# A change to a kernel

A Trainium2 kernel in raw Bass. Each change is traced through the code before it is run; then its result is given, and at the end why.

## The inputs

From the reference program:

~~~python
kernel_name = 'mk_vit_tower_d4_tok_img1024_r4_b042b9'
~~~

The reference program's inputs, by name, type and shape:

~~~text
x: float32 [16, 3, 112, 112]
L0_tok_W1: float32 [768, 256]
L0_tok_b1: float32 [256]
L0_tok_W2: float32 [256, 256]
L0_tok_b2: float32 [256]
L0_attn_Wq: float32 [512, 256]
L0_attn_Wkv_down: float32 [64, 256]
L0_attn_Wk_up: float32 [512, 64]
L0_attn_Wv_up: float32 [512, 64]
L0_attn_Wo: float32 [256, 512]
L0_ffn_Wg: float32 [256, 8]
L0_ffn_Ws1: float32 [256, 512]
L0_ffn_Ws3: float32 [256, 512]
L0_ffn_Ws2: float32 [512, 256]
L0_ffn_We1: float32 [8, 256, 512]
L0_ffn_We3: float32 [8, 256, 512]
L0_ffn_We2: float32 [8, 512, 256]
L1_attn_W1_q: float32 [64, 256]
L1_attn_W2_q: float32 [64, 256]
L1_attn_W1_k: float32 [64, 256]
L1_attn_W2_k: float32 [64, 256]
L1_attn_W_v: float32 [256, 256]
L1_attn_b_v: float32 [256]
L1_attn_W_out: float32 [256, 256]
L1_attn_b_out: float32 [256]
L1_ffn_w1: float32 [1024, 256]
L1_ffn_b1: float32 [1024]
L1_ffn_w2: float32 [256, 1024]
L1_ffn_b2: float32 [256]
L2_attn_Wq: float32 [256, 256]
L2_attn_bq: float32 [256]
L2_attn_Wk: float32 [256, 256]
L2_attn_bk: float32 [256]
L2_attn_Wv: float32 [256, 256]
L2_attn_bv: float32 [256]
L2_attn_Wo: float32 [256, 256]
L2_attn_bo: float32 [256]
L2_attn_conv_w: float32 [16, 16, 3]
L2_attn_conv_b: float32 [16]
L2_ffn_q_proj_w: float32 [128, 256]
L2_ffn_router_w: float32 [48, 128]
L2_ffn_aux_keys: float32 [1024, 128]
L2_ffn_aux_values: float32 [1024, 256]
L2_ffn_reliability_mask: float32 [1024]
L2_ffn_unc_w1: float32 [64, 256]
L2_ffn_unc_b1: float32 [64]
L2_ffn_unc_w2: float32 [1, 64]
L2_ffn_unc_b2: float32 [1]
L2_ffn_gate_w1: float32 []
L2_ffn_gate_bias: float32 []
L3_attn_Wq: float32 [256, 256]
L3_attn_Wk: float32 [256, 256]
L3_attn_Wv: float32 [256, 256]
L3_attn_Wo: float32 [256, 256]
L3_ffn_W_r: float32 [256, 256]
L3_ffn_W_k: float32 [256, 256]
L3_ffn_W_v: float32 [256, 256]
L3_ffn_mu_r: float32 [256]
L3_ffn_mu_k: float32 [256]
~~~

## The kernel

This version passes the check below. Parts that the changes do not touch are left out, as marked.

~~~python
from contextlib import ExitStack
from itertools import zip_longest
import numpy as np
import concourse.bass as bass
from concourse import mybir
ALU = mybir.AluOpType
ACT = mybir.ActivationFunctionType
AX = mybir.AxisListType
F32 = mybir.dt.float32
F16 = mybir.dt.float16
F8 = mybir.dt.float8e4
BF = mybir.dt.bfloat16
U32 = mybir.dt.uint32
P = 128
IMAGES = 16
TOK = 49
SLOT = 64
PAIR = 2
TILES = IMAGES // PAIR
LANES = 2
STEPS = TILES // LANES
# ... lines 22 to 26 left out
HEADS = 16
HD = D // HEADS
HPC = P // HD
HPAIRS = HEADS // 2
VW = HD + 1
BIG_HEADS = 8
BIG_HD = 64
BIG_D = BIG_HEADS * BIG_HD
BIG_C = BIG_D // P
# ... lines 36 to 39 left out
EXPERTS = 8
# ... lines 41 to 44 left out
GRAIN = P
SIDES = P // GRAIN
SLOT_TILES = (2 * IMAGES * TOK + EXPERTS * (GRAIN - 1)) // GRAIN * GRAIN // P
# ... lines 48 to 52 left out
LINES = 6
# ... lines 54 to 64 left out
SLOTS = 1024
# ... lines 66 to 69 left out
def done(i, lane):
    return i * LANES + (lane + 1)
# ... lines 72 to 75 left out
def spread(ap, axis, n):
    out = ap.unsqueeze(axis)
    shape = list(out.shape)
    shape[axis] = n
    return out.broadcast_to(shape)
# ... lines 81 to 85 left out
    def done(self, i, lane):
        return i * LANES + (self.base + lane + 1)
class Own:
    def __init__(self, sem):
        self.sem, self.n = sem, 0
class Chain:
    def __init__(self, eng, own):
        self.eng, self.own = eng, own
    def add(self, ins):
        self.own.n += 1
        ins.then_inc(self.own.sem, 1)
        return self.own.n
    def wait(self, n):
        self.eng.wait_ge(self.own.sem, n)
    def link(self, ins):
        self.wait(self.add(ins))
def lanes(i):
    return range(LANES) if i is not None else ()
# ... lines 104 to 111 left out
def build(nc, a, out):
    with ExitStack() as ctx:
        def sb(name, shape, dt=F32):
            return ctx.enter_context(nc.sbuf_tensor(name, shape, dt))
        def sem(name):
            return ctx.enter_context(nc.semaphore(name))
        ps = ctx.enter_context(nc.psum_tensor("ps", [P, 8, 512], F32))
        def bank(lane, k):
            return ps[:, 4 * lane + k, :]
        def banks(lane, k, n):
            return ps[:, 4 * lane + k:4 * lane + k + n, :]
# ... lines 123 to 162 left out
        ident = load("gate", "ident")
# ... lines 164 to 180 left out
        causal = load("gate", "causal")
# ... lines 182 to 196 left out
        for c in range(DC):
            loads["conv"].append((taps[c * SLOT:(c + 1) * SLOT].rearrange("p o s -> p (o s)"),
                                  a["taps"][c * HPC:(c + 1) * HPC].unsqueeze(0).broadcast_to([KWIN, HPC, HEADS * 3])))
# ... lines 200 to 221 left out
        loaded = {g: sem("loaded_" + g) for g in loads}
        def need(eng, group):
            eng.wait_ge(loaded[group], 16 * len(loads[group]))
        h = sb("h", [P, TILES, D])
        stat = sb("stat", [P, LANES, nc.vector.BN_STATS_DIM])
# ... lines 227 to 232 stand in the diff
        credit = sb("credit", [P, 1])
        spare_late = sb("spare_late", [P, LANES])
        spare_act = sb("spare_act", [P, LANES])
        xn = sb("xn", [P, LANES, D])
        xT = sb("xT", [P, LANES, DC, P])
        vbd = sb("vbd", [P, LANES, PAIR, HPAIRS, 2, VW])
        smax = sb("smax", [P, LANES, HEADS])
        rden = sb("rden", [P, LANES, HEADS])
        on = sb("on", [P, LANES, BIG_D])
        oT = sb("oT", [P, LANES, BIG_C, P])
        y = sb("y", [P, LANES, D])
        padded_words = 3300
        padded = sb("padded", [P, padded_words])
        arena_words = 13600
        arena = sb("arena", [P, arena_words])
# ... lines 248 to 256 left out
        shifted = cut.take([P, LANES, DC * PAIR, SLOT + 1])
        zeros = cut.take([P, HALF])
        zeroed = sem("zeroed")
        ones_set = sem("ones_set")
        stored = sem("stored")
# ... lines 262 to 274 left out
        norm_sems = {k: sem("norm_" + k) for k in ("stats", "veps", "rstd", "xn", "xT_psum", "xT")}
        NORMS = ("big", "experts", "lines", "quant", "conv", "memory", "rope", "mix")
        attention_sems = {k: sem("small_" + k) for k in (
# ... lines 278 to 280 left out
        room_sems = {"room": sem("room")}
        ROOMS = ("big", "lines", "quant", "conv", "memory", "rope", "mix")
        early, late_part = Own(sem("dve_early")), Own(sem("dve_late"))
        own_pool = Own(sem("pool_own"))
        def all_read(dve, room, steps=STEPS):
            dve.wait_ge(room["room"], room.base + LANES * steps + LANES)
        def norm_stats(dve, s, chain, i, src=h, into=None):
            into = meanvar if into is None else into
            for l in range(LANES):
                n = chain.add(nc.vector.bn_stats(stat[:, l], src[:, tile_of(i, l)] if src is h else src[:, l]))
            chain.wait(n)
            nc.vector.memset(spare[:], 0.0)
            for l in range(LANES):
                nc.vector.bn_aggr(into[:, l], stat[:, l]).then_inc(s["stats"], 1)
        def norm_power(pool, s, i, lane):
            pool.wait_ge(s["stats"], s.done(i, lane))
            nc.gpsimd.tensor_tensor(rstd[:, lane, 0:1], meanvar[:, lane, 1:2], eps[:, 0:1],
                                    ALU.add).then_inc(s["veps"], 1)
            pool.wait_ge(s["veps"], s.done(i, lane))
            nc.gpsimd.tensor_tensor(rstd[:, lane, 1:2], rstd[:, lane, 0:1], half_power[:, 0:1],
                                    ALU.pow).then_inc(s["rstd"], 1)
        def norm_apply(dve, s, i, lane, into=None):
            dve.wait_ge(s["rstd"], s.done(i, lane))
            nc.vector.tensor_scalar(xn[:, lane] if into is None else into[:, tile_of(i, lane)], h[:, tile_of(i, lane)], meanvar[:, lane, 0:1],
                                    rstd[:, lane, 1:2], ALU.subtract, ALU.mult).then_inc(s["xn"], 1)
        def norm_start(dve, s, chain, nxt, into=None):
# ... lines 307 to 310 left out
            if nxt is not None and nxt + 1 < STEPS:
                norm_stats(dve, s, chain, nxt + 1)
        def norm_finish(dve, s, nxt, into=None):
            if nxt is not None and nxt + 1 < STEPS:
                for l in range(LANES):
                    if into is None:
                        dve.wait_ge(s["xT_psum"], s.done(nxt, l))
                    norm_apply(dve, s, nxt + 1, l, into)
        def norm_powers(pool, s, i):
            for n in ((0, 1) if i == 0 else (i + 1,)):
                if n < STEPS:
                    for l in range(LANES):
                        norm_power(pool, s, n, l)
        def norm_turn(pe, s, i, lane, kept=None):
            pe.wait_ge(s["xn"], s.done(i, lane))
            x = xn[:, lane] if kept is None else kept[:, tile_of(i, lane)]
            for c in range(DC):
                mm = pe.transpose(bank(lane, 0)[:, c * P:(c + 1) * P], x[:, c * P:(c + 1) * P], ident[:])
# ... lines 329 to 346 left out
        def softmax_shift(dve, s, chain, sc, probs, i, lane):
            chain.link(nc.vector.tensor_reduce(smax[:, lane], sc, AX.X, ALU.max))
# ... lines 349 to 359 stand in the diff
            for q in range(HPAIRS):
                mm = pe.transpose(bank(lane, 2 + q // 4)[:, (q % 4) * P:(q % 4 + 1) * P],
                                  flat[:, q * P:(q + 1) * P], ident[:])
            mm.then_inc(s["pT_psum"], 1)
        def probs_keep(act, s, pT, i, lane):
            act.wait_ge(s["pT_psum"], s.done(i, lane))
            nc.scalar.copy(pT[:, lane].rearrange("p (g q) t -> p g (q t)", g=2), banks(lane, 2, 2)
                           ).then_inc(s["pT"], 1)
        def weigh(pe, s, pT, i, lane):
            pe.wait_ge(s["pT"], s.done(i, lane))
            pe.wait_ge(s["v"], s.done(i, lane))
            for q in range(HPAIRS):
                for b in range(PAIR):
                    mm = pe.matmul(bank(lane, 2)[SLOT * b:SLOT * (b + 1), q * 2 * VW:(q + 1) * 2 * VW],
                                   pT[:, lane, q, SLOT * b:SLOT * (b + 1)],
# ... lines 375 to 377 left out
        def normalise(dve, s, chain, bias, i, lane):
# ... lines 379 to 382 left out
            ins = nc.vector.tensor_tensor(dst, o[:, :, 0:HD], spread(rden[:, lane], 2, HD), ALU.mult)
# ... lines 384 to 387 left out
        def heads_turn(pe, s, i, lane):
            pe.wait_ge(s["on"], s.done(i, lane))
            for c in range(DC):
                mm = pe.transpose(bank(lane, 3)[:, c * P:(c + 1) * P], on[:, lane, c * P:(c + 1) * P],
                                  ident[:])
# ... lines 393 to 397 left out
        def project_out(pe, s, w, i, lane, k=2):
# ... lines 399 to 403 left out
        def residual(dve, s, room, chain, bias, i, lane, k=2):
# ... lines 405 to 410 left out
            nc.vector.tensor_tensor(h[:, n], h[:, n], src, ALU.add).then_inc(room["room"], 1)
# ... lines 412 to 414 left out
        common_in, expert_in, x_cleared = sem("common_in"), sem("expert_in"), sem("x_cleared")
# ... lines 416 to 421 left out
        def tokens_stage():
# ... lines 423 to 428 left out
            chunk_in = [sem(f"tok_chunk{g}") for g in range(PC // GROUP)]
            patches_in, hid_clear = sem("patches_in"), sem("tok_hid_clear")
            u_psum, hid_ready, y_psum, y_out = sem("tok_u"), sem("tok_hid"), sem("tok_y"), sem("tok_y_out")
# ... lines 432 to 496 left out
                nc.gpsimd.memset(credit[:], 0.0).then_inc(room_sems["room"], LANES)
            return dict(sync=sync, tensor=tensor, scalar=scalar, vector=vector, gpsimd=gpsimd, hid=(hid, hid_clear))
        def big_stage():
# ... lines 500 to 505 left out
            probs = cut.take([P, LANES, BIG_HEADS, SLOT])
            pT = cut.take([P, LANES, BIG_C, P])
            s = Shared(norm_sems, NORMS.index("big"))
            room = Shared(room_sems, ROOMS.index("big"))
            e = {k: sem("big_" + k) for k in (
# ... lines 511 to 516 left out
            def tensor(pe, before):
# ... lines 518 to 534 left out
                def steps(nxt, cur):
# ... lines 536 to 538 left out
                    for l in lanes(cur):
# ... lines 540 to 549 left out
                        mm.then_inc(e["scores"], 1)
# ... lines 551 to 579 left out
                    for l in lanes(cur):
                        pe.wait_ge(e["probs"], done(cur, l))
# ... lines 582 to 587 left out
                    for l in lanes(cur):
                        pe.wait_ge(e["pT"], done(cur, l))
# ... lines 590 to 605 left out
            def scalar(act, before):
# ... lines 607 to 612 left out
                def steps(nxt, cur):
# ... lines 614 to 623 left out
                    for l in lanes(cur):
                        act.wait_ge(e["shifted"], done(cur, l))
                        nc.scalar.activation(probs[:, l, :, 0:TOK], probs[:, l, :, 0:TOK], ACT.Exp,
                                             scale=float(BIG_HD) ** -0.5).then_inc(e["exps"], 1)
# ... lines 628 to 634 left out
                    for l in lanes(cur):
                        act.wait_ge(e["pT_psum"], done(cur, l))
                        nc.scalar.copy(pT[:, l], bank(l, 2).rearrange("p (q t) -> p q t", q=BIG_C)
                                       ).then_inc(e["pT"], 1)
# ... lines 639 to 644 left out
            def vector(dve, before):
# ... lines 646 to 651 left out
                first, second = Chain(dve, early), Chain(dve, late_part)
                def steps(nxt, cur):
# ... lines 654 to 657 left out
                    for l in lanes(cur):
                        dve.wait_ge(e["scores"], done(cur, l))
                        sc = banks(l, 2, 2)[:, :, 0:BIG_C * TOK].rearrange("p g (m k) -> p g m k", m=BIG_C)
                        mx = smax[:, l, 0:BIG_HEADS].rearrange("p (g m) -> p g m", g=2)
                        second.link(nc.vector.tensor_reduce(mx, sc, AX.X, ALU.max))
                        nc.vector.tensor_tensor(probs[:, l, :, 0:TOK].rearrange("p (m g) k -> p g m k", g=2), sc,
                                                spread(mx, 3, TOK), ALU.subtract).then_inc(e["shifted"], 1)
                    for l in lanes(cur):
# ... lines 666 to 669 left out
                        nc.vector.tensor_tensor(probs[:, l, :, 0:TOK], probs[:, l, :, 0:TOK], spread(rd, 2, TOK), ALU.mult
                                                ).then_inc(e["probs"], 1)
# ... lines 672 to 698 left out
        routed = {}
        def experts_stage():
# ... lines 701 to 709 left out
            both = cut.take([P, TILES + 1, EXPERTS], BF)
            earlier16 = cut.take([P, P], BF)
            ones16 = cut.take([P, P], BF)
# ... lines 713 to 722 left out
            slot_out = sb("slot_out", [P, 2, TILES], U32)[:]
# ... lines 724 to 727 left out
            share = sb("share", [P, 2, TILES])[:]
# ... lines 729 to 739 left out
            s = Shared(norm_sems, NORMS.index("experts"))
            e = {k: sem("moe_" + k) for k in (
                "logit_psum", "gates", "tables", "both", "rank", "slots", "owner",
# ... lines 743 to 749 stand in the diff
                with eng.Fori(0, STEPS - 1) as i:
                    through(front(i + 1, i))
            def in_half(ap, half):
# ... lines 753 to 755 left out
            def sync(sp):
                sp.wait_ge(room_sems["room"], TILES + LANES)
                for x in range(EXPERTS - 2, EXPERTS):
                    load_expert(sp, expert(x), x, expert_in)
                def fetch(i):
# ... lines 761 to 764 left out
                for i in range(AHEAD - 1):
                    fetch(i)
                sp.wait_ge(e["up"], UNITS)
                load_group(sp, "lines")
                for i in range(SLOT_TILES):
                    if i + AHEAD - 1 < SLOT_TILES:
# ... lines 771 to 777 stand in the diff
            def tensor(pe, before):
                need(pe, "gate")
# ... lines 780 to 794 left out
                for i in range(1, STEPS):
# ... lines 796 to 802 left out
                for t in range(TILES):
                    mm = pe.matmul(ps[:, 2, (t + 1) * EXPERTS:n].rearrange("p (t x) -> p t x", x=EXPERTS),
                                   ones16, spread(both[:, t], 1, TILES - t), start=False, stop=(t == TILES - 1))
# ... lines 806 to 915 left out
            def vector(dve, before):
                need(dve, "gate")
                first, second = Chain(dve, early), Chain(dve, late_part)
                def steps(nxt, cur):
# ... lines 920 to 925 left out
                    if cur is not None:
                        second.wait(late_part.n)
# ... lines 928 to 930 left out
                    if nxt is None:
                        second.wait(last)
# ... lines 933 to 956 left out
                chain.link(nc.vector.tensor_tensor(filled, spread(counts, 2, MOST), spread(grains[:, 0:MOST], 1, EXPERTS),
                                                   ALU.is_gt))
                chain.link(nc.vector.tensor_reduce(left, filled, AX.X, ALU.add))
                chain.link(nc.vector.tensor_scalar(sizes, left, float(GRAIN), None, ALU.mult))
                chain.link(nc.vector.tensor_tensor(before_it, spread(sizes, 1, EXPERTS), below[:], ALU.mult))
                chain.link(nc.vector.tensor_reduce(begin, before_it, AX.X, ALU.add))
                chain.link(nc.vector.tensor_tensor(base, ps[:, 2, 0:TILES * EXPERTS].rearrange("p (t x) -> p t x", x=EXPERTS),
                                                   spread(begin, 1, TILES), ALU.add))
                chain.link(nc.vector.tensor_tensor(picked, chosen, spread(base, 1, 2), ALU.mult))
                chain.link(nc.vector.tensor_reduce(slot, picked, AX.X, ALU.add))
# ... lines 967 to 969 left out
                chain.link(nc.vector.tensor_tensor(passed, spread(grains[0:1], 2, EXPERTS), spread(end[0:1], 1, GRAINS),
                                                   ALU.is_ge))
                chain.link(nc.vector.tensor_reduce(owner, passed, AX.X, ALU.add))
                nc.vector.tensor_scalar(owner_index, owner, float(EXPERTS - 1), None, ALU.min).then_inc(e["owner"], 1)
                for unit in range(UNITS):
                    gate_common(unit)
                def add_common(t, tiles):
                    dve.wait_ge(e["y_psum"], tiles + t + 1)
                    nc.vector.scalar_tensor_tensor(out=h[:, t], in0=ps[:, free[t], 0:D], scalar=1.0 / 3.0, in1=h[:, t],
# ... lines 979 to 981 left out
                for i in range(SLOT_TILES + 2):
                    if i < SLOT_TILES:
# ... lines 984 to 986 left out
                    if i >= 2:
                        n = i - 2
                        dve.wait_ge(e["y_psum"], EARLY + n + 1)
                        if n >= LANES:
                            dve.wait_ge(y_out[n % LANES], 16 * (n // LANES))
# ... lines 992 to 997 stand in the diff
                for i in range(STEPS):
                    norm_powers(pool, s, i)
                nc.gpsimd.tensor_copy(earlier16, earlier_rows[:]).then_inc(e["tables"], 1)
                nc.gpsimd.memset(ones16, 1.0).then_inc(e["tables"], 1)
# ... lines 1002 to 1007 stand in the diff
                    for k in range(2):
                        nc.gpsimd.indirect_dma_start(x_slots[:], bass.IndirectOffsetOnAxis(ap=slot_in[:, k, t:t + 1], axis=0),
                                                     kept[:, t], None).then_inc(e["sent"], 16)
                for k in range(LANES):
                    pool.wait_ge(y_out[k], 16 * SLOT_TILES // LANES)
# ... lines 1013 to 1028 left out
            routed["fetch"], routed["add"] = fetch_back, add_back
            return dict(sync=sync, tensor=tensor, scalar=scalar, vector=vector, gpsimd=gpsimd)
        second_words = LANES * (HEADS * (KPAD + SLOT) + HPAIRS * P)
        def small_buffers():
            cut = Carver(arena, arena_words)
            v = {
                "scores": cut.take([P, LANES, HEADS, KPAD]),
                "probs": cut.take([P, LANES, HEADS, SLOT]),
                "pT": cut.take([P, LANES, HPAIRS, P]),
                "kbd": cut.take([P, LANES, DC * PAIR * HPC * KPAD]),
                "qkT": cut.take([P, LANES, 2 * DC, P]),
            }
            v["qT"] = v["qkT"][:, :, 0:DC]
            v["kT"] = v["qkT"][:, :, DC:]
# ... lines 1043 to 1049 stand in the diff
            squares = cut.take([P, LANES, 2 * HEADS, LINES])
            norms = cut.take([P, LANES, 2 * HEADS])
            s = Shared(norm_sems, NORMS.index("lines"))
            t = Shared(attention_sems, ATTENTIONS.index("lines"))
            room = Shared(room_sems, ROOMS.index("lines"))
            e = {k: sem("line_" + k) for k in ("qk", "norm", "minors", "clamped", "scale", "lines",
                                               "lT_psum", "kT")}
            def kbd(lane):
                return v["kbd"][0:LC, lane, 0:PAIR * HEADS * TOK].rearrange(
                    "p (b h k) -> p b h k", b=PAIR, h=HEADS)
            def tensor(pe, before):
# ... lines 1061 to 1076 stand in the diff
                    yield
                    for l in lanes(nxt):
                        norm_turn(pe, s, nxt, l)
# ... lines 1080 to 1092 left out
                    for l in lanes(cur):
                        probs_turn(pe, t, probs[:, l], cur, l)
                    for l in lanes(cur):
                        weigh(pe, t, pT, cur, l)
# ... lines 1097 to 1099 left out
                    for l in lanes(nxt):
                        pe.wait_ge(e["lines"], done(nxt, l))
                        for g in range(2):
                            mm = pe.transpose(bank(l, 1)[0:LC, g * P:(g + 1) * P],
                                              lines[:, l, g * HEADS:(g + 1) * HEADS].rearrange("p h c -> p (h c)"),
                                              ident[:])
# ... lines 1106 to 1110 left out
                return rounds(pe, steps, before)
            def scalar(act, before):
                need(act, "lines")
# ... lines 1114 to 1125 stand in the diff
                    for l in lanes(nxt):
                        act.wait_ge(e["clamped"], done(nxt, l))
                        nc.scalar.activation(norms[:, l], norms[:, l], ACT.Sqrt).then_inc(e["scale"], 1)
# ... lines 1129 to 1137 left out
                    for l in lanes(nxt):
                        values_keep(act, t, nxt, cur, l)
                return rounds(act, steps, before)
# ... lines 1141 to 1170 stand in the diff
                        first.link(nc.vector.tensor_tensor(squares[:, l], lines[:, l], lines[:, l], ALU.mult))
                        nc.vector.tensor_reduce(norms[:, l], squares[:, l], AX.X, ALU.add).then_inc(e["norm"], 1)
                        dve.wait_ge(e["norm"], done(nxt, l))
                        first.link(nc.vector.tensor_scalar(norms[:, l], norms[:, l], 1e-24, None, ALU.max))
                        nc.vector.reciprocal(norms[:, l], norms[:, l]).then_inc(e["clamped"], 1)
                    yield
                    for l in lanes(cur):
                        normalise(dve, t, second, bv1, cur, l)
                    yield
                    for l in lanes(nxt):
                        dve.wait_ge(e["scale"], done(nxt, l))
                        first.add(nc.vector.tensor_tensor(squares[:, l, HEADS:], lines[:, l, HEADS:, ::-1],
                                                          spread(norms[:, l, HEADS:], 2, LINES), ALU.mult))
                        first.link(nc.vector.tensor_tensor(lines[:, l, 0:HEADS], lines[:, l, 0:HEADS],
                                                           spread(norms[:, l, 0:HEADS], 2, LINES), ALU.mult))
# ... lines 1186 to 1198 stand in the diff
            def gpsimd(pool):
                need(pool, "lines")
                chain = Chain(pool, own_pool)
                routed["fetch"](pool, 0)
# ... lines 1203 to 1209 stand in the diff
                        chain.link(nc.gpsimd.tensor_tensor(outer[:, l], spread(p[:, 0], 3, 4), spread(p[:, 1], 2, 4),
                                                           ALU.mult))
                        o = outer[:, l]
                        at = 0
                        for r in range(3):
                            ins = nc.gpsimd.tensor_tensor(lines[:, l, :, at:at + 3 - r], o[:, :, r, r + 1:4],
                                                          o[:, :, r + 1:4, r], ALU.subtract)
                            at += 3 - r
# ... lines 1218 to 1230 stand in the diff
            w8 = cut.take([P, QC, D], F8)
            b16 = cut.take([P, D], F16)
            y16 = cut.take([P, LANES, D], F16)
            s = Shared(norm_sems, NORMS.index("quant"))
            room = Shared(room_sems, ROOMS.index("quant"))
            e = {k: sem("quant_" + k) for k in ("up", "h_lo", "h_hi", "w8", "y_psum")}
# ... lines 1237 to 1284 left out
            def vector(dve, before):
                need(dve, "quant")
                first, second = Chain(dve, early), Chain(dve, late_part)
# ... lines 1288 to 1334 left out
        def conv_stage():
            v, cut = small_buffers()
            scores, probs, pT = v["scores"], v["probs"], v["pT"]
# ... lines 1338 to 1343 left out
            e = {k: sem("conv_" + k) for k in ("clear", "band", "qT", "kpad",
                                               "raw_psum", "raw")}
            def kbd(lane, c):
                n = PAIR * HPC * KPAD
                return v["kbd"][:, lane, c * n:(c + 1) * n].rearrange("p (b k h) -> p b k h", b=PAIR, h=HPC)
            def tensor(pe, before):
                need(pe, "conv")
                def steps(nxt, cur):
                    for l in lanes(cur):
# ... lines 1353 to 1362 left out
                        mm.then_inc(t["scores"], 1)
# ... lines 1364 to 1392 left out
                    for l in lanes(nxt):
                        pe.wait_ge(t["kbd_lo"], t.done(nxt, l))
                        pe.wait_ge(t["kbd_hi"], t.done(nxt, l))
# ... lines 1396 to 1434 left out
            def block_keys(eng, i, l, c, name):
                eng.wait_ge(e["kpad"], after(i))
                (nc.vector if name == "kbd_lo" else nc.gpsimd).tensor_tensor(
                    kbd(l, c), spread(kpad[:, l, c], 3, HPC), spread(spread(head_mask[:], 1, KPAD), 1, PAIR),
                    ALU.mult).then_inc(t[name], 1)
            def vector(dve, before):
# ... lines 1441 to 1449 left out
                first, second = Chain(dve, early), Chain(dve, late_part)
                def steps(nxt, cur):
# ... lines 1452 to 1455 left out
                    for l in lanes(cur):
                        dve.wait_ge(t["scores"], t.done(cur, l))
# ... lines 1458 to 1463 left out
                        second.wait(n)
# ... lines 1465 to 1503 left out
        def memory_stage():
            cut = Carver(arena, arena_words)
            scores = cut.take([P, LANES, SLOTS])
# ... lines 1507 to 1522 left out
            e = {k: sem("mem_" + k) for k in (
# ... lines 1524 to 1535 left out
            def tensor(pe, before):
# ... lines 1537 to 1551 left out
                def steps(a, b, c):
# ... lines 1553 to 1559 left out
                    for l in lanes(b):
# ... lines 1561 to 1569 left out
                        mm.then_inc(e["scores"], 1)
# ... lines 1571 to 1604 left out
            def scalar(act, before):
# ... lines 1606 to 1609 left out
                def steps(a, b, c):
                    if a == 0:
                        act.wait_ge(e["rk_psum"], 1)
                        nc.scalar.mul(rkT[0:RDP].rearrange("p (g n) -> p g n", g=2), banks(0, 0, 2)[0:RDP],
                                      float(RD) ** -0.5).then_inc(e["rk"], 1)
# ... lines 1615 to 1636 left out
            def vector(dve, before):
                need(dve, "memory")
                first, second = Chain(dve, early), Chain(dve, late_part)
# ... lines 1640 to 1654 left out
                def steps(a, b, c):
# ... lines 1656 to 1660 left out
                    for l in lanes(b):
                        dve.wait_ge(e["scores"], done(b, l))
                        scored = banks(l, 2, 2).rearrange("p g n -> p (g n)")
                        nc.vector.memset(spare_late[:, l:l + 1], 0.0)
                        n = second.add(nc.vector.max(top[:, l], scored))
                        second.wait(n)
                        second.add(nc.vector.tensor_scalar(lowest[:, l:l + 1], top[:, l, 0:1], -1.0, None, ALU.mult))
                        nc.vector.match_replace(rest[:, l], top[:, l], scored, MASKED).then_inc(e["rest"], 1)
                    yield
                    if a == 0:
# ... lines 1671 to 1673 left out
                        first.wait(early.n)
# ... lines 1675 to 1697 left out
                    if a is not None and a + 1 < STEPS:
# ... lines 1699 to 1701 left out
                        first.wait(early.n)
                    if a == STEPS - 1:
                        first.wait(early.n)
# ... lines 1705 to 1708 left out
                chain.link(nc.vector.tensor_tensor(doubt, doubt, spread(uw2[:], 1, TILES), ALU.mult))
                nc.vector.tensor_reduce(learned, doubt, AX.X, ALU.add).then_inc(e["learned"], 1)
                dve.wait_ge(e["mean"], 1)
                chain.link(nc.vector.tensor_reduce(mean, bank(0, 0)[:, 0:TILES], AX.X, ALU.add))
# ... lines 1713 to 1739 left out
            def gpsimd(pool):
                for i in range(STEPS):
                    norm_powers(pool, s, i)
                    for l in range(LANES):
                        pool.wait_ge(s["xn"], s.done(i, l))
                        nc.gpsimd.tensor_tensor(h[:, tile_of(i, l)], h[:, tile_of(i, l)], xn[:, l], ALU.add
                                                ).then_inc(e["added"], 1)
# ... lines 1747 to 1753 stand in the diff
            t = Shared(attention_sems, ATTENTIONS.index("rope"))
            room = Shared(room_sems, ROOMS.index("rope"))
            e = {k: sem("rope_" + k) for k in ("turned", "qkT_psum", "kT")}
            def kbd(lane, c):
                n = PAIR * HPC * TOK
                return v["kbd"][:, lane, c * n:(c + 1) * n].rearrange("p (b h k) -> p b h k", b=PAIR, h=HPC)
            def tensor(pe, before):
# ... lines 1761 to 1775 stand in the diff
                    yield
                    for l in lanes(nxt):
                        norm_turn(pe, s, nxt, l)
# ... lines 1779 to 1792 left out
                    for l in lanes(cur):
                        probs_turn(pe, t, probs[:, l], cur, l)
                    for l in lanes(cur):
                        weigh(pe, t, pT, cur, l)
# ... lines 1797 to 1803 left out
                    for l in lanes(nxt):
                        pe.wait_ge(e["turned"], done(nxt, l))
                        for k in range(2 * DC):
                            mm = pe.transpose(bank(l, 1)[:, k * P:(k + 1) * P], turned[:, l, k * P:(k + 1) * P], ident[:])
# ... lines 1808 to 1813 left out
            def scalar(act, before):
                need(act, "rope")
                def steps(nxt, cur):
# ... lines 1817 to 1819 left out
                    for l in lanes(cur):
                        softmax_exp(act, t, probs[:, l, :, 0:TOK], float(HD) ** -0.5, cur, l)
                    for l in lanes(cur):
                        probs_keep(act, t, pT, cur, l)
# ... lines 1824 to 1835 left out
            def block_keys(eng, i, l, c, name):
                eng.wait_ge(e["kT"], done(i, l))
                (nc.vector if name == "kbd_lo" else nc.gpsimd).tensor_tensor(
                    kbd(l, c), spread(images(v["kT"][:, l, c]), 2, HPC),
                    spread(spread(head_mask[:], 2, TOK), 1, PAIR), ALU.mult).then_inc(t[name], 1)
            def vector(dve, before):
                need(dve, "rope")
                clear_probs(dve, probs)
                first, second = Chain(dve, early), Chain(dve, late_part)
                def steps(nxt, cur):
                    if nxt is None:
                        all_read(dve, room, steps=STEPS - 1)
                    norm_start(dve, s, first, nxt)
# ... lines 1849 to 1860 stand in the diff
                        qk = bank(l, 1).rearrange("p (h d) -> p h d", d=HD)
                        first.add(nc.vector.tensor_tensor(turned[:, l].rearrange("p (h d) -> p h d", d=HD), qk,
                                                          spread(rcos[:], 1, 2 * HEADS), ALU.mult))
                        pairs = bank(l, 1).rearrange("p (h d j) -> p h d j", d=HD // 2, j=2)
                        first.link(nc.vector.tensor_tensor(
                            swapped[:, l].rearrange("p (h d j) -> p h d j", d=HD // 2, j=2), pairs[:, :, :, ::-1],
                            spread(rsin[:].rearrange("p (d j) -> p d j", j=2), 1, 2 * HEADS), ALU.mult))
# ... lines 1868 to 1870 left out
                    for l in lanes(cur):
                        normalise(dve, t, second, None, cur, l)
                    yield
                    for l in lanes(nxt):
                        block_keys(dve, nxt, l, 0, "kbd_lo")
                    yield
                    norm_finish(dve, s, nxt)
                    for l in lanes(cur):
                        residual(dve, t, room, second, None, cur, l, 1)
# ... lines 1880 to 1882 left out
            def gpsimd(pool):
                need(pool, "rope")
                for i in range(STEPS):
                    norm_powers(pool, s, i)
                    for l in range(LANES):
                        block_keys(pool, i, l, 1, "kbd_hi")
            return dict(tensor=tensor, scalar=scalar, vector=vector, gpsimd=gpsimd)
        def mix_stage():
# ... lines 1891 to 1902 left out
            e = {k: sem("mix_" + k) for k in ("shifted", "r", "k", "r_psum", "k_psum", "opened", "kact",
# ... lines 1904 to 1949 left out
            def scalar(act, before):
                def steps(nxt, cur):
                    for l in lanes(nxt):
                        act.wait_ge(s["xT_psum"], s.done(nxt, l))
                        nc.scalar.copy(shifted[:, l, :, 1:], bank(l, 0)[:, 0:D].rearrange("p (q t) -> p q t", t=SLOT)
                                       ).then_inc(e["shifted"], 1)
# ... lines 1956 to 1968 left out
            def vector(dve, before):
# ... lines 1970 to 1973 left out
                first = Chain(dve, early)
                def steps(nxt, cur):
# ... lines 1976 to 1978 left out
                    for l in lanes(nxt):
                        dve.wait_ge(e["shifted"], done(nxt, l))
# ... lines 1981 to 2041 left out
def lay_out(x):
# ... lines 2043 to 2060 left out
    causal = np.zeros((P, TOK), f)
# ... lines 2062 to 2136 left out
~~~

## The check

Each version is built for the chip and then run in the instruction-level simulator with its race detector on. The run must end, and the outputs must be finite and agree with the reference within bounds. A version can fail by a data race, a semaphore race, a deadlock, NaN or inf, wrong values, a read of memory that it has not written, or a refusal by the build. The simulator fills memory that was never written with NaN and refuses most reads of bytes that still belong to an earlier tile.

## Change 1, to the kernel above

~~~diff
--- before.py
+++ after.py
@@ -227,6 +227,9 @@
         meanvar = sb("meanvar", [P, LANES, 2])
         rstd = sb("rstd", [P, LANES, 2])
         half_power = sb("half_power", [P, 1])
+        ident16 = sb("ident16", [P, P], BF)
+        causal16 = sb("causal16", [P, HPC, TOK], BF)
+        masks = sem("masks")
         eps = sb("eps", [P, 1])
         one = sb("one", [P, 1])
         spare = sb("spare", [P, LANES])
@@ -349,11 +352,20 @@
             nc.vector.tensor_tensor(probs, sc, spread(smax[:, lane], 2, TOK),
                                     ALU.subtract).then_inc(s["shifted"], 1)
         def softmax_exp(act, s, probs, scale, i, lane):
-            act.wait_ge(s["shifted"], s.done(i, lane))
+            act.wait_ge(s["shifted"], s.done(i, lane) - TILES)
             nc.scalar.activation(probs, probs, ACT.Exp, scale=scale).then_inc(s["probs"], 1)
         def clear_probs(dve, probs):
             chain = Chain(dve, early)
             chain.link(nc.vector.memset(probs, 0.0))
+        def put_mask(pe, lane):
+            pe.wait_ge(masks, 2)
+            for g in range(2):
+                pe.matmul(bank(lane, 2 + g)[:, 0:HPC * TOK], ident16[:], causal16[:].rearrange("p h k -> p (h k)"),
+                          start=True, stop=False)
+        def scored(lane):
+            return banks(lane, 2, 2)[:, :, 0:HPC * TOK].rearrange("p g (h k) -> p g h k", h=HPC)
+        def by_group(ap):
+            return ap.rearrange("p (g h) k -> p g h k", g=2)
         def probs_turn(pe, s, probs, i, lane):
             pe.wait_ge(s["probs"], s.done(i, lane))
             flat = probs.rearrange("p h k -> p (h k)")
@@ -743,7 +755,7 @@
                 "sent", "xg_psum", "xgT", "up", "silu", "made", "madeT_psum", "madeT", "y_psum", "y")}
             xg_in = [sem(f"moe_xg_in{k}") for k in range(AHEAD)]
             y_out = [sem(f"moe_y_out{k}") for k in range(LANES)]
-            free = (1, 2, 3, 4, 5, 6, 7, 0)
+            free = (1, 0, 4, 2, 3, 5, 6, 7)
             got = [sem(f"moe_got{i}") for i in range(STEPS)]
             def opening(eng, front, before):
                 through(zip_longest(before, front(0, None)))
@@ -771,7 +783,7 @@
                         fetch(i + AHEAD - 1)
                     sp.wait_ge(e["y"], EARLY + i + 1)
                     sp.dma_start(y_slots[i * P:(i + 1) * P], y[:, i % LANES]).then_inc(y_out[i % LANES], 16)
-                for i in range(2):
+                for i in range(3):
                     sp.wait_ge(got[i], 16 * 2 * LANES)
                 for g in LATE:
                     load_group(sp, g)
@@ -992,6 +1004,9 @@
                         nc.vector.tensor_copy(y[:, n % LANES], ps[:, 1, 0:D]).then_inc(e["y"], 1)
                 for t in range(EARLY, TILES):
                     add_common(t, SLOT_TILES)
+                    if t == TILES - 3:
+                        dve.wait_ge(e["y"], SLOT_TILES + t + 1)
+                        routed["add"](dve, chain, 0)
                 dve.wait_ge(e["y"], SLOT_TILES + TILES)
             def gpsimd(pool):
                 need(pool, "gate")
@@ -1002,6 +1017,8 @@
                 nc.gpsimd.memset(both[:, TILES], 0.0).then_inc(e["tables"], 1)
                 pads = hidden.rearrange("p f t (b s) -> p (f t b) s", b=PAIR)[:, :, TOK:SLOT]
                 nc.gpsimd.memset(pads, 0.0).then_inc(e["tables"], 1)
+                nc.gpsimd.tensor_copy(ident16[:], ident[:]).then_inc(masks, 1)
+                nc.gpsimd.tensor_copy(causal16[:], spread(causal[:], 1, HPC)).then_inc(masks, 1)
                 pool.wait_ge(e["slots"], 2)
                 pool.wait_ge(x_cleared, 16)
                 for t in range(TILES):
@@ -1043,7 +1060,7 @@
             return v, cut
         def lines_stage():
             v, cut = small_buffers()
-            scores, probs, pT = v["scores"], v["probs"], v["pT"]
+            probs, pT = v["probs"], v["pT"]
             flat = cut.take([P, LANES, D])
             outer = cut.take([P, LANES, 2 * HEADS, 4, 4])
             lines = cut.take([P, LANES, 2 * HEADS, LINES])
@@ -1061,16 +1078,18 @@
                 need(pe, "lines")
                 def steps(nxt, cur):
                     for l in lanes(cur):
+                        if cur == 0:
+                            pe.wait_ge(room["room"], room.done(cur, l))
+                        put_mask(pe, l)
+                    for l in lanes(cur):
                         pe.wait_ge(t["kbd_lo"], t.done(cur, l))
                         pe.wait_ge(t["kbd_hi"], t.done(cur, l))
-                        if cur == 0:
-                            pe.wait_ge(room["room"], room.done(cur, l))
                         for g in range(2):
                             for b in range(PAIR):
                                 mm = pe.matmul(bank(l, 2 + g)[SLOT * b:SLOT * (b + 1), 0:HPC * TOK],
                                                v["qT"][0:LC, l, 0, SLOT * b:SLOT * (b + 1)],
                                                kbd(l)[:, b, g * HPC:(g + 1) * HPC].rearrange("p h k -> p (h k)"),
-                                               start=True, stop=True)
+                                               start=False, stop=True)
                         mm.then_inc(t["scores"], 1)
                     for l in lanes(cur):
                         pe.wait_ge(t["v"], t.done(cur, l))
@@ -1114,12 +1133,14 @@
                 def steps(nxt, cur):
                     for l in lanes(nxt):
                         norm_keep(act, s, nxt, l)
+                    for l in lanes(cur):
+                        act.wait_ge(t["scores"], t.done(cur, l))
+                        nc.scalar.activation(by_group(probs[:, l, :, 0:TOK]), scored(l), ACT.Exp,
+                                             scale=float(LINES) ** -0.5).then_inc(t["probs"], 1)
                     for l in lanes(nxt):
                         act.wait_ge(t["qk_psum"], t.done(nxt, l))
                         nc.scalar.copy(flat[:, l], bank(l, 1)[:, 0:D]).then_inc(e["qk"], 1)
                     yield
-                    for l in lanes(cur):
-                        softmax_exp(act, t, probs[:, l, :, 0:TOK], float(LINES) ** -0.5, cur, l)
                     for l in lanes(cur):
                         probs_keep(act, t, pT, cur, l)
                     yield
@@ -1141,30 +1162,24 @@
             def block_keys(eng, t, i, l, b, name):
                 eng.wait_ge(e["kT"], done(i, l))
                 keys = v["kT"][0:LC, l, 0, SLOT * b:SLOT * b + TOK]
-                (nc.vector if name == "kbd_lo" else nc.gpsimd).tensor_tensor(
+                nc.vector.tensor_tensor(
                     kbd(l)[:, b], spread(keys, 1, HEADS), spread(line_mask[:], 2, TOK),
                     ALU.mult).then_inc(t[name], 1)
             def vector(dve, before):
                 need(dve, "lines")
-                clear_probs(dve, probs)
                 first, second = Chain(dve, early), Chain(dve, late_part)
                 def steps(nxt, cur):
                     if nxt is None:
                         all_read(dve, room, steps=STEPS - 1)
                     if nxt == 0:
-                        routed["add"](dve, first, 0)
                         norm_stats(dve, s, first, 0)
                         for l in lanes(nxt):
                             norm_apply(dve, s, nxt, l)
-                    yield
-                    for l in lanes(cur):
-                        dve.wait_ge(t["scores"], t.done(cur, l))
-                        sc = scores[:, l, :, 0:TOK]
-                        second.link(nc.vector.tensor_tensor(
-                            sc.rearrange("p (g h) k -> p g h k", g=2),
-                            banks(l, 2, 2)[:, :, 0:HPC * TOK].rearrange("p g (h k) -> p g h k", h=HPC),
-                            spread(spread(causal[:], 1, HPC), 1, 2), ALU.add))
-                        softmax_shift(dve, t, second, sc, probs[:, l, :, 0:TOK], cur, l)
+                        clear_probs(dve, probs)
+                    if nxt is not None and nxt + 1 < STEPS:
+                        routed["add"](dve, first, nxt + 1)
+                        norm_stats(dve, s, first, nxt + 1)
+                    yield
                     yield
                     for l in lanes(nxt):
                         dve.wait_ge(e["minors"], done(nxt, l))
@@ -1186,13 +1201,11 @@
                         nc.vector.tensor_copy(lines[:, l, HEADS:], squares[:, l, HEADS:]).then_inc(e["lines"], 1)
                     for l in lanes(nxt):
                         block_keys(dve, t, nxt, l, 0, "kbd_lo")
-                    yield
-                    if nxt is not None and nxt + 1 < STEPS:
-                        routed["add"](dve, first, nxt + 1)
-                        norm_stats(dve, s, first, nxt + 1)
+                        block_keys(dve, t, nxt, l, 1, "kbd_hi")
+                    yield
+                    norm_finish(dve, s, nxt)
                     for l in lanes(cur):
                         residual(dve, t, room, second, bo1, cur, l, 1)
-                    norm_finish(dve, s, nxt)
                     if nxt is None:
                         all_read(dve, room)
                 return rounds(dve, steps, before)
@@ -1203,7 +1216,11 @@
                 routed["fetch"](pool, 1)
                 for l in range(LANES):
                     norm_power(pool, s, 0, l)
+                routed["fetch"](pool, 2)
                 for i in range(STEPS):
+                    if i + 1 < STEPS:
+                        for l in range(LANES):
+                            norm_power(pool, s, i + 1, l)
                     for l in range(LANES):
                         pool.wait_ge(e["qk"], done(i, l))
                         p = flat[:, l].rearrange("p (s h c) -> p s h c", s=2, c=4)
@@ -1218,13 +1235,8 @@
                             if r < 2:
                                 chain.add(ins)
                         ins.then_inc(e["minors"], 1)
-                    for l in range(LANES):
-                        block_keys(pool, t, i, l, 1, "kbd_hi")
-                    if i < 2:
-                        routed["fetch"](pool, 2 + i)
-                    if i + 1 < STEPS:
-                        for l in range(LANES):
-                            norm_power(pool, s, i + 1, l)
+                    if i == 0:
+                        routed["fetch"](pool, 3)
             return dict(tensor=tensor, scalar=scalar, vector=vector, gpsimd=gpsimd)
         def quant_stage():
             cut = late
@@ -1747,7 +1759,7 @@
             return dict(tensor=tensor, scalar=scalar, vector=vector, gpsimd=gpsimd)
         def rope_stage():
             v, cut = small_buffers()
-            scores, probs, pT = v["scores"], v["probs"], v["pT"]
+            probs, pT = v["probs"], v["pT"]
             turned = cut.take([P, LANES, 2 * D])
             swapped = cut.take([P, LANES, 2 * D])
             s = Shared(norm_sems, NORMS.index("rope"))
@@ -1761,15 +1773,17 @@
                 need(pe, "rope")
                 def steps(nxt, cur):
                     for l in lanes(cur):
+                        if cur == 0:
+                            pe.wait_ge(room["room"], room.done(cur, l))
+                        put_mask(pe, l)
+                    for l in lanes(cur):
                         pe.wait_ge(t["kbd_lo"], t.done(cur, l))
                         pe.wait_ge(t["kbd_hi"], t.done(cur, l))
-                        if cur == 0:
-                            pe.wait_ge(room["room"], room.done(cur, l))
                         for c in range(DC):
                             for b in range(PAIR):
                                 mm = pe.matmul(bank(l, 2 + c)[SLOT * b:SLOT * (b + 1), 0:HPC * TOK],
                                                v["qT"][:, l, c, SLOT * b:SLOT * (b + 1)],
-                                               kbd(l, c)[:, b].rearrange("p h k -> p (h k)"), start=True, stop=True)
+                                               kbd(l, c)[:, b].rearrange("p h k -> p (h k)"), start=False, stop=True)
                         mm.then_inc(t["scores"], 1)
                     for l in lanes(cur):
                         pe.wait_ge(t["v"], t.done(cur, l))
@@ -1849,12 +1863,10 @@
                     yield
                     for l in lanes(cur):
                         dve.wait_ge(t["scores"], t.done(cur, l))
-                        sc = scores[:, l, :, 0:TOK]
-                        second.link(nc.vector.tensor_tensor(
-                            sc.rearrange("p (g h) k -> p g h k", g=2),
-                            banks(l, 2, 2)[:, :, 0:HPC * TOK].rearrange("p g (h k) -> p g h k", h=HPC),
-                            spread(spread(causal[:], 1, HPC), 1, 2), ALU.add))
-                        softmax_shift(dve, t, second, sc, probs[:, l, :, 0:TOK], cur, l)
+                        second.link(nc.vector.tensor_reduce(smax[:, l].rearrange("p (g h) -> p g h", g=2), scored(l), AX.X, ALU.max))
+                        nc.vector.tensor_tensor(by_group(probs[:, l, :, 0:TOK]), scored(l),
+                                                spread(smax[:, l].rearrange("p (g h) -> p g h", g=2), 3, TOK),
+                                                ALU.subtract).then_inc(t["shifted"], 1)
                     yield
                     for l in lanes(nxt):
                         dve.wait_ge(t["qk_psum"], t.done(nxt, l))
~~~

### Trace

1. Hunks in order.
 - Setup: adds `ident16` [128,128] BF, `causal16` [128,HPC,TOK] BF and semaphore `masks`.
 - Helpers: `softmax_exp` waits TILES (8) lower; `put_mask`, `scored` and `by_group` are new, on banks 4*lane+2 and +3.
 - Experts: `free` is permuted over the banks, sync waits got[0..2], vector calls `routed["add"](…, 0)` at t = 5, gpsimd writes both mask tables.
 - Lines tensor: mask matmul first, scores with `start=False`, room wait moved.
 - Lines scalar: Exp straight from PSUM; the later softmax is removed.
 - Lines vector: `clear_probs`, add and stats move; softmax goes; both key halves are built here; `norm_finish` precedes `residual`.
 - Lines gpsimd: powers and fetches move; keys are removed.
 - Rope: mask matmul in tensor; vector reduces and subtracts from PSUM.

2. Mask tables. `need(pool, "gate")` precedes both copies, and `ident` and `causal` are both loaded in "gate". Each copy adds 1 to `masks`, and PE waits for 2, so both are whole. The sources are fp32 SBUF and the outputs bf16 SBUF, with no PSUM on GpSimd. `heads_turn` packs DC*P columns of D; bank(l,1) holds 2*DC*P columns. The width `HPC * TOK` already fits one bank in the old scores, and the mask writes the same width. SBUF growth is 256 bytes plus HPC*49*2 bytes per partition, which is small; no total can be formed.

3. Accumulation. `put_mask` does start=True over all 128 partitions of bank 2+g. Per the Trainium skill's PSUM page this clears the bits of the bank over the written quadrants and then sets those of the written columns. The scores then write partitions 0..63 and 64..127, the same columns, with start=False, so they add to the mask. No other start=True enters that bank between the two: lane 1's mask goes to banks 6 and 7. Mask and scores both start at row 0, and the PE completes matmuls in order. The sum equals the old `raw + causal`, apart from bf16 rounding of the mask; zero is exact.

4. Is bank 2 or 3 still being read when `put_mask` runs early, before the kbd waits? For cur = 1, lane 0, the previous users are the tile-0 transposes (read by `probs_keep`, awaited through pT), `weigh` (read by `normalise`, awaited through on) and `heads_turn` in bank 3 (read by a copy that must precede the projection). The PE meets those waits inside the prior round. The copy's own wait is in left-out lines. `residual(..., 1)` reads bank 1, not these. The same holds for cur = 3 and for rope.

5. For cur = 0 in lines, the room wait is TILES + l + 1, already reached by the stage before experts, so it does not protect banks 2, 3, 6 and 7 from experts' `add_common`. Does anything else? PE has already run round (0, None), where `norm_turn` waits xn. DVE issues that `norm_apply` after its final `dve.wait_ge(e["y"], SLOT_TILES + TILES)`, so every common read has completed. For rope the room wait stays ahead of the mask, and lane 1 asks for one more than lane 0. Closed.

6. Lines Exp. ACT waits t["scores"] done(cur,l), then reads PSUM and writes probs. The next PE write to those banks is `probs_turn`, which waits t["probs"]. Tile cur-1's probs were read by transposes ahead of these scores in PE order. `clear_probs` is linked on DVE before kbd_lo of tile 0, and scores(0) waits kbd_lo. So clear precedes Exp.

7. Can the unshifted Exp overflow? Both line halves are multiplied by an inverse norm, so a dot product is at most 1 in size, times 6**-0.5. A row masked everywhere would give denominator 0. The filling of `causal` beyond `np.zeros((P, TOK))` is left out; causal rows keep their own token, and nothing printed masks a pad row.

8. Counting `shifted`. Lines no longer increments it, so every later stage stands 8 lower; `softmax_exp` subtracts TILES and now serves only later stages. Rope's increment remains, one per lane and tile. This needs lines ahead of conv and rope in ATTENTIONS, which is left out, as is conv's softmax.

9. Removed Pool keys also removed Pool's kT wait. Could Pool at i = 1 overwrite `lines` while PE transposes tile 0? Pool waits e["qk"] done(1,l); ACT raises it after qk_psum(1), and PE issues that after the tile-0 transposes of the previous round. Matmuls complete in program order, so the reads are over. `flat`: ACT's copy for tile 1 comes after its `clamped`(0) wait, which follows minors(0). kbd_hi on DVE waits kT(nxt), which follows scores(cur) on PE, so the old keys are read. The later Pool increments of kbd_hi are behind lines' data through the PE waits.

10. Fetch and add order. Pool: fetch 0, fetch 1, power(0), fetch 2, then at i = 0 power(1), minors(0), fetch 3. If two buffers alternate (the fetch body is left out), fetch 2 follows stats(0), which DVE raises after add(0); fetch 3 follows stats(1), after add(1). DVE: add(1) in round 0, add(2) in round 1, add(3) in round 2. Each has its fetch issued before Pool depends on that add: stats(3) is awaited at i = 2, and fetch 3 was issued at i = 0. No cycle. Sync's wait on got[2] needs stats(0) only; the "lines" group was requested earlier.

11. Add(0) in experts at t = 5. Does it deadlock? Fetch 0 needs the y_out counts, raised after the slot tiles, which DVE has finished by then. The e["y"] target SLOT_TILES + 6 is exactly the count after t = 5, given EARLY at most 5; EARLY is left out. h[0] and h[1] are complete by that count.

12. Round order in lines. ACT: `norm_keep`(nxt) waits PE's `norm_turn`(nxt), which waits xn from DVE's previous round; scores(cur) stand earlier on PE. Then Exp, then qk. DVE round 0: stats(0), apply(0), clear, add(1), stats(1). meanvar(0) was consumed by Pool before rstd, and apply(0) precedes the linked clear. Pool's power(1) waits stats(1), after apply(0). In the last trip nxt+1 = 4 is skipped. `norm_finish` before `residual` waits xT_psum(nxt), reachable on PE without that residual.

13. Rope vector. `smax` viewed [p,2,8] matches the reduce of [p,2,8,49]; the spread at axis 3 gives [p,2,8,49]. One PSUM tensor input with one SBUF input is legal. The reduce is linked before the subtract. The local `scored` in the memory stage is local to its function and shadows nothing here.

14. `free` is a permutation of 0..7 still. Bank 2 goes to t = 3 instead of t = 1, bank 0 to t = 1, bank 4 to t = 2. Late tiles 5, 6, 7 use banks 5, 6, 7. DVE indexes the same table; whether the PE's writes meet other readers depends on left-out lines. Nothing printed shows a collision.

15. Weighing. No printed line produces a fault. The riskiest new access is `put_mask` writing banks 2 and 3 ahead of the kbd waits; for lines tile 0 it is closed by `pe.wait_ge(s["xn"], s.done(i, lane))` in the preceding round. What remains is unseen: the bank permutation, the fetch buffers and the ATTENTIONS order. The forecast is a pass.

Verdict before the run: it passes the check (chance of passing: 75 in 100).

### Result

The version passed the check. It also gave the right result on a Trainium2 chip.

## Why change 1 passed

A near version failed with a data race:

~~~text
RaceCondition: Single-core race (core 0)
READ(h) without proper synchronization with prior op WRITE(h) which is DVE instruction #247, but this READ is only synchronized with DVE instructions through #246.
Prior Instruction I-6568 : DVE TensorScalarPtr wait:S[moe_y_psum]>=22 out=[dt.float32@h_set+256:[[2048, 128], [1, 256]]] in=[dt.float32@ps_set:[[4096, 128], [1, 256]], 0.3333333333333333, dt.float32@h_set+256:[[2048, 128], [1, 256]]] op0=AluOpType.mult reverse0=False op1=AluOpType.add reverse1=False apply_transpose=False is_tensor_scalar_addr=False is_scalar_tensor_tensor=True is_tensor_tensor_scan=False negate_second_output=False  update:S[moe_y]++1
[cut]
~~~

From that version to this one:

~~~diff
--- before.py
+++ after.py
@@ -1006,4 +1006,5 @@
                     add_common(t, SLOT_TILES)
                     if t == TILES - 3:
+                        dve.wait_ge(e["y"], SLOT_TILES + t + 1)
                         routed["add"](dve, chain, 0)
                 dve.wait_ge(e["y"], SLOT_TILES + TILES)
~~~

The early `routed["add"](dve, chain, 0)` is the weak place. It runs while the common-expert additions are still being issued, and it uses `h` of the first step, tiles 0 and 1.

The near version lacks only `dve.wait_ge(e["y"], SLOT_TILES + t + 1)`. Its message names the write as a DVE instruction on `h_set+256`, 256 wide and waiting for `moe_y_psum` 22. `SLOT_TILES` is (1568 + 1016) // 128 = 20, so this is `add_common(1, SLOT_TILES)`, the addition to tile 1. The message does not print the reader; likely it is the add-back of step 0 on the same engine.

At t = 5 the added wait asks for 20 + 5 + 1 = 26. That is the `e["y"]` count once all 20 slot copies and the additions for tiles 0 to 5 are complete, so both tiles are finished first.

The deciding rule is that queue order on VectorE is not a completion fence. The message enforces it, and the Trainium skill's VectorE page says a same-engine read-after-write needs a semaphore. That page also measured that one intervening operation removes the stale read, and additions for tiles 2 to 5 intervene here. Harm on a chip from the near version is therefore unclear, and not run.

The trace in hindsight. The forecast was right. Step 11 decided it: it recounts `SLOT_TILES + 6` and concludes "`h[0]` and `h[1]` are complete by that count". It asks only about deadlock, though, and does not say that without the wait the add-back would race with DVE's own additions.

Step 15 ranks `put_mask` as the riskiest access; the near run puts a proven risk at the added wait.



Step 11 left EARLY open; the message's 22 shows tile 1 in the late loop, so EARLY is at most 1. Steps 4, 8, 10 and 14 rested partly on left-out lines: the bank 3 copy, the ATTENTIONS order, the fetch buffers and the bank users. The pass found no fault there for this version.

To carry over. When an operation that reads a buffer is moved up behind writers on the same VectorE queue, check that a semaphore wait covers the last needed write, and recount its value from all earlier increments.
